# A change to a kernel

A Trainium2 kernel in raw Bass. Each change is traced through the code before it is run; then its result is given, and at the end why.

## The inputs

The reference program's inputs, by name, type and shape:

~~~text
L0_attn_x: float32 [4, 1024, 256]
L0_attn_W_qkv: float32 [768, 256]
L0_attn_W_out: float32 [256, 256]
L0_ffn_shared_w1: float32 [1024, 256]
L0_ffn_shared_b1: float32 [1024]
L0_ffn_shared_w2: float32 [256, 1024]
L0_ffn_shared_b2: float32 [256]
L0_ffn_router_w: float32 [8, 256]
L0_ffn_router_b: float32 [8]
L0_ffn_spec_w1: float32 [8, 1024, 256]
L0_ffn_spec_b1: float32 [8, 1024]
L0_ffn_spec_w2: float32 [8, 256, 1024]
L0_ffn_spec_b2: float32 [8, 256]
~~~

## The kernel

This version passes the check below. Parts that the changes do not touch are left out, as marked.

~~~python
from contextlib import ExitStack, contextmanager
import concourse.bass as bass
from concourse import mybir
F32 = mybir.dt.float32
I32 = mybir.dt.int32
HALF = mybir.dt.bfloat16
ALU = mybir.AluOpType
ACT = mybir.ActivationFunctionType
X = mybir.AxisListType.X
P = 128
B, T, D = 4, 1024, 256
N_TOK = B * T
HEADS, HD = 16, 16
BUCKET = 64
FF = 1024
EXPERTS = 8
TOP = 2
KC = D // P
FC = FF // P
TILES = N_TOK // P
BT = T // P
# ... lines 22 to 24 left out
TILE = 2 * P
SLOT_TILES = TOP * N_TOK // TILE + EXPERTS - 1
SLOTS = SLOT_TILES * TILE
SHARED = N_TOK // TILE
HEAD = 10
# ... lines 30 to 42 stand in the diff
C_TRI = C_MASK + CW
C_ONE = C_TRI + P
# ... lines 45 to 51 left out
def build(nc, xT_d, x_d, wqkv_d, wout_d, ffn_d, b1_d, b2_d, rw_d, const_d, out_d):
    with ExitStack() as ctx:
        def sb(name, shape, dt):
            return ctx.enter_context(nc.sbuf_tensor(name, shape, dt))
        def sem(name):
# ... lines 57 to 71 stand in the diff
        gate = sb("gate", [P, TOP, TILES], F32)
        slot_f = sb("slot_f", [P, TILES, TOP], F32)
        slot_i = sb("slot_i", [P, TILES, TOP], I32)
        small = sb("small", [P, 16 * TILES], F32)
        expert_f = sb("expert_f", [P, SLOT_TILES], F32)
# ... lines 77 to 89 stand in the diff
        stage = [carve("A", CHUNK) for _ in range(2)]
        wqkv = [carve("A", KC * 3 * D, HALF).rearrange("p (c n) -> p c n", c=KC) for _ in range(2)]
        wout = carve("A", KC * D).rearrange("p (c n) -> p c n", c=KC)
        xs = [carve("A", 2 * KC * P, HALF).rearrange("p (k n) -> p k n", k=2 * KC) for _ in range(2)]
        qs = carve("A", D)
        eq = [carve("A", D) for _ in range(2)]
        ek = [carve("A", D) for _ in range(2)]
        r_at = at["A"]
        vx = [carve("A", KC * CW).rearrange("p (g n) -> p g n", g=KC) for _ in range(2)]
        qT = [carve("A", D) for _ in range(2)]
        mc = [carve("A", KC * NW).rearrange("p (g n) -> p g n", g=KC) for _ in range(2)]
        attn_at = at["A"]
        attn = [carve("A", D) for _ in range(2)]
# ... lines 103 to 108 stand in the diff
        den = carve("A", HEADS)
        rden = carve("A", HEADS)
        stats = carve("A", 6)
# ... lines 112 to 115 left out
        n_te = TILES * EXPERTS
# ... lines 117 to 122 left out
        yo = [carve("B", 2 * D).rearrange("p (h n) -> p h n", h=2) for _ in range(2)]
        b2 = [carve("B", D) for _ in range(2)]
        res = [carve("B", 2 * D).rearrange("p (h n) -> p h n", h=2) for _ in range(2)]
# ... lines 126 to 141 stand in the diff
        num_ps = NUM[:, 0:KC * NW].rearrange("p (g n) -> p g n", g=KC)
        H = bank[0:4]
        Y = bank[4:6]
        TB = [b[:, :].bitcast(HALF)[:, 0:4 * P] for b in bank[6:8]]
        PRE, TOT = bank[4], bank[5]
# ... lines 147 to 153 stand in the diff
        s_qmax, s_qsub, s_mask, s_den, s_attn = sem("s_qmax"), sem("s_qsub"), sem("s_mask"), sem("s_den"), sem("s_attn")
# ... lines 155 to 169 stand in the diff
        def wait(eng, semaphore, n, alone=False):
            if not isinstance(n, int) or n > 0:
                eng.wait_ge(semaphore, n)
            if not isinstance(n, int) and (alone or eng.engine == mybir.EngineType.Pool):
                eng.sem_inc(s_passed, 1)
        def live(t, lag, n=TILES):
            return not isinstance(t, int) or 0 <= t - lag < n
        @contextmanager
        def loop(eng, start, end, by):
            with eng.Fori(0, (end - start) // by) as n:
                yield n * by + start
# ... lines 181 to 189 left out
            return (k // 2) % 2
        def loads(t, k, per, more):
# ... lines 192 to 199 stand in the diff
        def ffn_tiles(eng, tile, first=lambda tile: tile(0, 0, None)):
            first(tile)
            with loop(eng, 2, HEAD, 2) as i0:
# ... lines 203 to 214 left out
        @block.sync
        def _(sp):
# ... lines 217 to 222 stand in the diff
            sp.dma_start(stage[0], ffn_d[0]).then_inc(ld_w[0], 16)
            zero_v = slot_d.rearrange("s n -> (s n)").rearrange("(t p m) -> t p m", t=TILES, p=P)
            def step(t, k):
                if live(t, 0):
                    wait(sp, s_res, t - 3)
                    sp.dma_start(xr[k % 4], one(x_v, t)).then_inc(ld_xr[k % 4], 16)
                if k % 2 == 0 and live(t, -2) and (isinstance(t, int) or k < BT - 2):
                    wait(sp, s_xl, t)
                    src = xT_d[:, :, (t + 2) * P:(t + 4) * P] if isinstance(t, int) else \
                        xT_d[:, :, bass.ds((t + 2) * P, TILE)]
                    sp.dma_start(xT[half_of(k + 2)], src).then_inc(ld_xT[half_of(k + 2)], 16)
# ... lines 234 to 251 stand in the diff
                for k in range(BT):
                    step(t0 + k, k)
            for t in range(TILES - BT, TILES + A_LAG):
# ... lines 255 to 265 stand in the diff
            def load_rows(i, p, view, j):
                wait(sp, s_T, 2 * (i - 1))
# ... lines 268 to 274 stand in the diff
                                      min_val=0, max_val=EXPERTS - 1)
                    sp.dma_start(b2[p], b2_d[bass.ds(e, 1), :].rearrange("a n -> (a n)").partition_broadcast(P))\
                        .then_inc(ld_b2[p], 16)
# ... lines 278 to 294 stand in the diff
                p = i % 2
                load_rows(i + 2, p, ffn_slot, i + 2 - HEAD)
                store_y(i, p, y_tok, i)
                load_addend(i + 2, p, i + 2 - HEAD, None)
            with loop(sp, HEAD, TAIL - 3, 2) as i0:
                for p in range(2):
                    i = i0 + p
                    n = i0 + (p - HEAD)
# ... lines 303 to 308 stand in the diff
                    load_rows(i + 2, p, ffn_slot, i + 2 - HEAD)
                else:
# ... lines 311 to 345 stand in the diff
            terms = [(0, 0), (0, 1), (1, 0)]
            def context(u, k, r):
# ... lines 348 to 353 left out
                for g in range(KC):
                    mm = pe.matmul(ctx_ps[:, g, :], ek[k % 2][rows_, g * P:(g + 1) * P], vx[k % 2][rows_, g, :],
                                   start=(k == 0 and r == 0 and g == 0), stop=(k == BT - 1 and r == 1),
                                   skip_group_check=True)
                mm.then_inc(s_ctx, 1)
            def project(out, k, lo, hi):
                for n, (xp, wp) in enumerate(terms):
                    for c in range(KC):
                        mm = pe.matmul(out, xs[k % 2][:, xp * KC + c, :], wqkv[wp][:, c, lo:hi],
                                       start=(n == 0 and c == 0), stop=(n == len(terms) - 1 and c == KC - 1))
                return mm
            def step(t, k):
                if live(t, 1):
# ... lines 367 to 369 left out
                    for g in range(KC):
                        mm = pe.transpose(EQT[:, g * P:(g + 1) * P], eq[(k - 1) % 2][:, g * P:(g + 1) * P], ident)
                    mm.then_inc(s_eqT, 1)
                if live(t, 2):
# ... lines 374 to 377 left out
                    mm.then_inc(s_attnT, 1)
                if live(t, 4):
                    wait(pe, s_x2, t - 3)
                    wait(pe, s_lgo, t - 4)
                    for g in range(KC):
                        mm = pe.transpose(X2B[:, g * P:(g + 1) * P], x2[k % 2][:, g * P:(g + 1) * P], ident)
                    mm.then_inc(s_x2T, 1)
                if live(t, 0):
                    wait(pe, s_xl, t + 1)
# ... lines 387 to 390 left out
                if live(t, 1):
                    wait(pe, s_qTe, t)
                    wait(pe, s_attn, t - 1)
                    for r in range(2):
                        wait(pe, s_mask, 2 * (t - 1) + r + 1)
                        for g in range(KC):
                            o = g * P + BUCKET * r
                            mm = pe.matmul(num_ps[BUCKET * r:BUCKET * (r + 1), g, :],
                                           qT[(k - 1) % 2][:, o:o + BUCKET], mc[r][:, g, :], start=True, stop=True)
                    mm.then_inc(s_num, 1)
                    context(t - 1, (k - 1) % BT, 1)
                if live(t, 2):
                    wait(pe, s_aTe, t - 1)
                    wait(pe, s_res, t - 2)
                    for g in range(KC):
                        mm = pe.matmul(WO[:, 0:D], attnT[k % 2][:, g * P:(g + 1) * P], wout[:, g, :],
                                       start=(g == 0), stop=(g == KC - 1))
                    mm.then_inc(s_wo, 1)
                if live(t, 4):
                    wait(pe, s_x2Te, t - 3)
                    for g in range(KC):
                        mm = pe.matmul(X2B[:, D:D + EXPERTS], x2T[:, g * P:(g + 1) * P], rw[:, g, :],
                                       start=(g == 0), stop=(g == KC - 1))
# ... lines 414 to 420 stand in the diff
                wait(pe, ld_rows[p], 8 * (i - p) + 16)
                for h in range(2):
                    for k in range(4):
                        mm = pe.transpose(TB[h][:, k * P:(k + 1) * P], rows[p][:, h, k * P:(k + 1) * P], ident_h[:])
# ... lines 425 to 435 stand in the diff
                for f in range(FC):
# ... lines 437 to 443 stand in the diff
                wait(pe, s_yo, 2 * i)
                if ranks:
                    pe.wait_ge(s_hot, 1)
                    pe.matmul(PRE[:, 0:n_te], const[:, C_TRI:C_TRI + P], r_tmp[0], start=True, stop=True)
                    pe.matmul(TOT[:, 0:n_te], const[:, C_ONE:C_ONE + P], r_tmp[0], start=True, stop=True)\
                        .then_inc(s_rank, 1)
                if more:
                    turn(i + 1, 1 - p)
                if ranks:
                    pe.wait_ge(s_ranked, 1)
                for f in range(FC):
# ... lines 455 to 461 stand in the diff
                                           stop=(f == FC - 1 and src is hl))
                mm.then_inc(s_y, 1)
            def first(tile):
                turn(0, 0)
                pe.wait_ge(s_wl, W_CHUNKS)
                tile(0, 0, None)
                tile(1, 1, None, ranks=True)
                pe.wait_ge(s_slots, 1)
# ... lines 470 to 472 left out
        def _(act):
            def split_x(t, k):
                wait(act, ld_xT[half_of(k)], loads(t, k, 4, 1))
# ... lines 476 to 486 stand in the diff
                    wait(act, s_num, t - 2)
                    act.activation(qT[(k - 1) % 2], EQT[:, 0:D], ACT.Copy).then_inc(s_qTe, 1)
                if live(t, 2):
                    wait(act, s_attnT, t - 1)
                    wait(act, s_wo, t - 3)
                    act.activation(attnT[k % 2], ATT[:, 0:D], ACT.Copy).then_inc(s_aTe, 1)
                if live(t, 4):
                    wait(act, s_x2T, t - 3)
                    wait(act, s_lg, t - 4)
# ... lines 496 to 501 stand in the diff
                    act.activation(eq[k % 2], qs, ACT.Exp).then_inc(s_expq, 1)
                    wait(act, s_kv, t + 1)
                    wait(act, s_ctx, 2 * (t - 1))
# ... lines 505 to 517 stand in the diff
            act.activation(r_tmp[1], r_tmp[0], ACT.Exp).then_inc(s_rexp, 1)
# ... lines 519 to 529 left out
            def tile(i, p, n, more=True):
                if n is not None:
                    e = act.value_load(expert_i[0:1, n:n + 1] if isinstance(n, int) else expert_i[0:1, bass.ds(n, 1)],
                                       min_val=0, max_val=EXPERTS - 1)
                for f in range(FC):
                    wait(act, s_h, 8 * i + f + 1)
                    if f % 2 == 0:
                        wait(act, s_lo, 4 * i + f // 2 - 1)
                    bias = b1[:, EXPERTS * FC + f:EXPERTS * FC + f + 1] if n is None else b1[:, bass.ds(e * FC + f, 1)]
                    act.activation(hf[f // 2 % 2][:, f % 2 * TILE:(f % 2 + 1) * TILE], H[f % 4][:, 0:TILE],
                                   ACT.Gelu_apprx_tanh, bias=bias).then_inc(s_g, 1)
                    if f % 2 == 0 and f:
                        high(i, f // 2 - 1)
                high(i, FC // 2 - 1)
                if more:
                    evacuate(i + 1, 1 - p)
            def first(tile):
                act.wait_ge(s_lgo, TILES)
                act.wait_ge(s_wl, W_CHUNKS)
# ... lines 549 to 551 left out
                act.wait_ge(s_slots, 1)
# ... lines 553 to 555 left out
        def _(dve):
            def context_before(k, r):
                if k == 0 and r == 0:
                    dve.memset(mc[0][:, :, 0:CW], 0.0).then_inc(s_mask, 1)
                else:
                    dve.tensor_tensor(mc[r][:, :, 0:CW], ctx_ps, mask.unsqueeze(1).to_broadcast([P, KC, CW]),
                                      ALU.mult).then_inc(s_mask, 1)
# ... lines 563 to 566 left out
            def step(t, k):
                if live(t, 1):
                    wait(dve, s_ctx, 2 * (t - 1) + 1)
                    wait(dve, s_num, t - 1)
                    context_before((k - 1) % BT, 1)
# ... lines 572 to 579 stand in the diff
                    wait(dve, s_q, t + 1)
# ... lines 581 to 583 left out
                    dve.tensor_tensor(heads(qs), heads(Q[:, 0:D]), qmax.unsqueeze(2).to_broadcast([P, HEADS, HD]),
                                      ALU.subtract).then_inc(s_qsub, 1)
# ... lines 586 to 602 left out
                if live(t, 2):
                    wait(dve, s_wo, t - 1)
                    wait(dve, ld_xr[(k - 2) % 4], loads(t, k, 4, 1 if k % 4 >= 2 else 0))
                    dve.tensor_tensor(s[k % 2], WO[:, 0:D], xr[(k - 2) % 4], ALU.add).then_inc(s_res, 1)
                    wait(dve, s_res, t - 1)
                    dve.bn_stats(stats, s[k % 2]).then_inc(s_st, 1)
                    wait(dve, s_rstd, t - 3)
                    wait(dve, s_st, t - 1, alone=True)
                    dve.bn_aggr(mv[k % 2], stats).then_inc(s_mv, 1)
                if live(t, 4):
                    wait(dve, s_lg, t - 3)
                    row = logits[:, t - 4, :] if isinstance(t, int) else \
# ... lines 615 to 621 stand in the diff
            dve.tensor_copy(wqkv[0], wqkv_f).then_inc(s_r, 1)
            dve.wait_ge(s_const, 16)
            for j in range(2):
                for g in range(KC):
                    dve.tensor_scalar(mc[j][:, g, CW:NW], mask[:, P:CW], GUARD, None, ALU.mult)
# ... lines 627 to 632 stand in the diff
                done[0] += 1
                ins.then_inc(s_r, 1)
                dve.wait_ge(s_r, done[0])
# ... lines 636 to 659 left out
            def pick_second():
                pick(top2, hot2)
                dve.tensor_tensor(r_tmp[0], hot1, hot2, ALU.add).then_inc(s_hot, 1)
# ... lines 663 to 667 left out
            def place():
# ... lines 669 to 672 left out
                dve.tensor_copy(tmp, PRE[:, 0:n_te]).then_inc(s_ranked, 1)
# ... lines 674 to 700 left out
                dve.tensor_copy(expert_i[:], expert_f[:]).then_inc(s_slots, 1)
            def low(i, g):
                wait(dve, s_hh, 4 * i + g + 1)
                dve.tensor_tensor(hl[:, 2 * g:2 * g + 2].rearrange("p f n -> p (f n)"), hf[g % 2],
                                  hh[:, 2 * g:2 * g + 2].rearrange("p f n -> p (f n)"), ALU.subtract)\
                    .then_inc(s_lo, 1)
            def outputs(i, p, n, a):
# ... lines 708 to 772 stand in the diff
            def split_x(t, k):
# ... lines 774 to 789 stand in the diff
                if live(t, 3):
# ... lines 791 to 797 stand in the diff
                    wait(pool, s_rstd, t - 2)
                    pool.tensor_scalar(ve, mv[k % 2][:, 1:2], EPS, None, ALU.add).then_inc(s_ve, 1)
# ... lines 800 to 871 stand in the diff
    from concourse.bass_utils import run_bass_kernel_spmd
    a = {k: np.asarray(v) for k, v in inputs.items()}
    def chunks(m):
        return np.ascontiguousarray(m.reshape(-1, P, m.shape[1]).transpose(1, 0, 2))
    x = a["L0_attn_x"].reshape(N_TOK, D)
    w1 = np.concatenate([a["L0_ffn_spec_w1"], a["L0_ffn_shared_w1"][None]])
# ... lines 878 to 885 stand in the diff
    const[:, C_MASK:C_MASK + P] = p[:, None] // HD == p[None] // HD
    const[:, C_MASK + P:C_MASK + CW] = p[:, None] // HD == np.arange(GH)[None]
# ... lines 888 to 907 left out
~~~

## The check

Each version is built for the chip and then run in the instruction-level simulator with its race detector on. The run must end, and the outputs must be finite and agree with the reference within bounds. A version can fail by a data race, a semaphore race, a deadlock, NaN or inf, wrong values, a read of memory that it has not written, or a refusal by the build. The simulator fills memory that was never written with NaN and refuses most reads of bytes that still belong to an earlier tile. The race detector takes semaphore waits and drains, with what follows from them, as order. Queue order serves between TensorE's matmuls and transposes, except in the row-tile case below; on another engine it does not order a compute instruction's write after an earlier compute instruction's read, whatever the distance. It also counts as data races, when nothing orders them, two engines on one PSUM bank and 32-partition quadrant, reads included; two matmuls from different row tiles of one tiling mode into one bank and quadrant; and two Pool instructions in which different Q7 cores both read or both write the same 16 partitions, the cores being counted from each operand's start partition. A wait on an engine's compute instruction covers its earlier compute instructions. Most reads of SBUF or PSUM bytes last written under another tensor's name are refused, padding included.

## Change 1, to the kernel above

~~~diff
--- before.py
+++ after.py
@@ -30,13 +30,14 @@
 TAIL = HEAD + SLOT_TILES
 N_FFN = SHARED + SLOT_TILES
 EW = 2 * KC * FF
-CHUNK = 1024
-W_CHUNKS = (EXPERTS + 1) * EW // CHUNK
+ALL_W = (EXPERTS + 1) * EW
+W_CHUNKS = TILES
+CHUNK = ALL_W // W_CHUNKS
 NEG = -0.5
 EPS = 1e-5
-LN_LAG = 2
 A_LAG = 4
-SC = 2
+GROUP = 4
+GROUPS = TILES // GROUP
 GUARD = 1e-6 * HD ** 0.5
 C_ID = 0
 C_MASK = C_ID + P
@@ -57,15 +58,16 @@
             return ctx.enter_context(nc.semaphore(name))
         def sems(name, n):
             return [sem(f"{name}{i}") for i in range(n)]
-        x2_d = nc.dram_tensor("x2_rows", (N_TOK, D), F32, kind="Internal").ap()
+        res_d = nc.dram_tensor("residual_rows", (N_TOK, D), F32, kind="Internal").ap()
         tok_d = nc.dram_tensor("token_rows_split", (N_TOK, 2 * D), HALF, kind="Internal").ap()
         slot_d = nc.dram_tensor("slot_rows_split", (SLOTS, 2 * D), HALF, kind="Internal").ap()
         ytok_d = nc.dram_tensor("shared_out_rows", (N_TOK, D), F32, kind="Internal").ap()
         yslot_d = nc.dram_tensor("slot_out_rows", (SLOTS, D), F32, kind="Internal").ap()
-        W = sb("weights", [P, (EXPERTS + 1) * 2 * EW], HALF)
+        W = sb("weights", [P, 2 * ALL_W], HALF)
         const = sb("const", [P, C_N], F32)
         ident_h = sb("ident_h", [P, P], HALF)
         b1 = sb("b1", [P, (EXPERTS + 1) * FC], F32)
+        b2s = sb("b2_shared", [P, D], F32)
         rw = sb("rw", [P, KC, EXPERTS], F32)
         zero = sb("zero", [P, SLOTS * 2 * D // (TILES * P)], HALF)
         logits = sb("logits", [P, TILES, EXPERTS], F32)
@@ -77,13 +79,13 @@
         expert_i = sb("expert_i", [P, SLOT_TILES], I32)
         ident = const[:, C_ID:C_ID + P]
         mask = const[:, C_MASK:C_MASK + CW]
-        region = sb("region", [P, 12900], F32)
+        region = sb("region", [P, 13216], F32)
         at = {"A": 0, "B": 0}
         def carve(stage, cols, dt=F32):
             n = cols if dt is not HALF else cols // 2
             v = region[:, at[stage]:at[stage] + n]
             at[stage] += n
-            assert at[stage] <= 12900, at
+            assert at[stage] <= 13216, at
             return v if dt is F32 else v.bitcast(dt)
         xT = [carve("A", KC * TILE).rearrange("p (c n) -> p c n", c=KC) for _ in range(2)]
         xr = [carve("A", D) for _ in range(4)]
@@ -103,6 +105,7 @@
         attnT = [carve("A", D) for _ in range(2)]
         x2 = [carve("A", D) for _ in range(2)]
         x2s = [carve("A", 2 * D, HALF) for _ in range(2)]
+        x2b = [carve("A", D) for _ in range(2)]
         s = [carve("A", D) for _ in range(2)]
         x2T = carve("A", D)
         qmax = carve("A", HEADS)
@@ -126,16 +129,14 @@
         sc_at = at["B"]
         g1 = [carve("B", D) for _ in range(4)]
         g2 = [carve("B", D) for _ in range(4)]
-        acc = [carve("B", D) for _ in range(4)]
-        normed = [carve("B", D) for _ in range(4)]
-        b2s = carve("B", D)
+        acc = [carve("B", D) for _ in range(2 * GROUP)]
         cstats = carve("B", 6)
-        cmv = [carve("B", 2) for _ in range(4)]
-        cve = carve("B", 1)
-        crstd = [carve("B", 1) for _ in range(4)]
-        idx = [carve("B", 8).bitcast(I32) for _ in range(4)]
-        sc = [region[:, sc_at + i * SC * D:sc_at + (i + 1) * SC * D].bitcast(HALF)
-              .rearrange("p (t n) -> p t n", t=SC) for i in range(4)]
+        cmv = carve("B", 2 * GROUP * 2).rearrange("p (q n) -> p q n", n=2)
+        cve = carve("B", GROUP)
+        crstd = [carve("B", GROUP) for _ in range(2)]
+        idx = [carve("B", TOP * GROUP).bitcast(I32) for _ in range(4)]
+        sc = [region[:, sc_at + i * GROUP * D:sc_at + (i + 1) * GROUP * D].bitcast(HALF)
+              .rearrange("p (t n) -> p t n", t=GROUP) for i in range(4)]
         bank = [ctx.enter_context(nc.psum_tensor(f"bank{i}", [P, 512], F32)) for i in range(8)]
         Q, KV, EQT, CTX, NUM, ATT, WO, X2B = bank
         ctx_ps = CTX[:, 0:KC * CW].rearrange("p (g n) -> p g n", g=KC)
@@ -147,7 +148,7 @@
         s_const, s_wq, s_w0, ld_b2s = sem("s_const"), sem("s_wq"), sem("s_w0"), sem("ld_b2s")
         s_init, s_passed = sem("s_init"), sem("s_passed")
         ld_xT, ld_xr, ld_w = sems("ld_xT", 2), sems("ld_xr", 4), sems("ld_w", 2)
-        st_x2, st_rows, st_zero = sems("st_x2", 2), sems("st_rows", 2), sem("st_zero")
+        st_res, st_rows, st_zero = sems("st_res", 2), sems("st_rows", 2), sem("st_zero")
         s_q, s_kv, s_eqT, s_ctx = sem("s_q"), sem("s_kv"), sem("s_eqT"), sem("s_ctx")
         s_num, s_attnT, s_wo = sem("s_num"), sem("s_attnT"), sem("s_wo")
         s_x2T, s_lg = sem("s_x2T"), sem("s_lg")
@@ -155,15 +156,16 @@
         s_res, s_st, s_mv, s_x2, s_lgo = sem("s_res"), sem("s_st"), sem("s_mv"), sem("s_x2"), sem("s_lgo")
         s_expk, s_vc, s_expq, s_qTe = sem("s_expk"), sem("s_vc"), sem("s_expq"), sem("s_qTe")
         s_aTe, s_x2Te, s_xh, s_x2h, s_wh = sem("s_aTe"), sem("s_x2Te"), sem("s_xh"), sem("s_x2h"), sem("s_wh")
-        s_wl, s_ve, s_rstd, s_x2l, s_xl = sem("s_wl"), sem("s_ve"), sem("s_rstd"), sem("s_x2l"), sem("s_xl")
+        s_wl, s_ve, s_rstd, s_x2l, s_xl, s_x2b = (
+            sem("s_wl"), sem("s_ve"), sem("s_rstd"), sem("s_x2l"), sem("s_xl"), sem("s_x2b"))
         s_r, s_rexp, s_rsub, s_hot, s_rank, s_ranked, s_slots = (
             sem("s_r"), sem("s_rexp"), sem("s_rsub"), sem("s_hot"), sem("s_rank"), sem("s_ranked"), sem("s_slots"))
         ld_rows, ld_b2, ld_res, st_y = sems("ld_rows", 2), sems("ld_b2", 2), sems("ld_res", 2), sems("st_y", 2)
         ld_sc, st_sc = sems("ld_sc", 4), sems("st_sc", 4)
-        ld_acc, ld_g, st_out = sems("ld_acc", 4), sems("ld_g", 4), sems("st_out", 4)
+        ld_acc, ld_g, st_out = sems("ld_acc", 2 * GROUP), sems("ld_g", GROUP), sems("st_out", 2 * GROUP)
         s_T, s_h, s_y = sem("s_T"), sem("s_h"), sem("s_y")
         s_XT, s_g, s_hh = sem("s_XT"), sem("s_g"), sem("s_hh")
-        s_lo, s_ym, s_yo = sem("s_lo"), sem("s_ym"), sem("s_yo")
+        s_lo, s_yo = sem("s_lo"), sem("s_yo")
         s_idx, s_cadd, s_cst, s_cmv = sem("s_idx"), sem("s_cadd"), sem("s_cst"), sem("s_cmv")
         s_cfin, s_cve, s_crstd = sem("s_cfin"), sem("s_cve"), sem("s_crstd")
         block = ctx.enter_context(nc.Block())
@@ -192,8 +194,11 @@
             return (t - k) * (16 // per) + (k // per + more) * 16
         def one(view, i):
             return view[i] if isinstance(i, int) else view[bass.ds(i, 1)].rearrange("a p n -> p (a n)")
+        def w_part(t, part):
+            return W[:, part * ALL_W + t * CHUNK:part * ALL_W + (t + 1) * CHUNK] if isinstance(t, int) else \
+                W[:, bass.ds(t * CHUNK + part * ALL_W, CHUNK)]
         tok_v = tok_d.rearrange("(t p) n -> t p n", p=P)
-        x2_v = x2_d.rearrange("(t p) n -> t p n", p=P)
+        res_v = res_d.rearrange("(t p) n -> t p n", p=P)
         x_v = x_d.rearrange("(t p) n -> t p n", p=P)
         out_v = out_d.rearrange("(t p) n -> t p n", p=P)
         yt_v = ytok_d.rearrange("(t p) n -> t p n", p=P)
@@ -217,6 +222,8 @@
             sp.dma_start(wqkv_f, wqkv_d).then_inc(s_wq, 16)
             sp.dma_start(xT[0], xT_d[:, :, 0:TILE]).then_inc(ld_xT[0], 16)
             sp.dma_start(const[:], const_d).then_inc(s_const, 16)
+            sp.dma_start(b2s[:], b2_d[EXPERTS:EXPERTS + 1, :].rearrange("a n -> (a n)").partition_broadcast(P))\
+                .then_inc(ld_b2s, 16)
             sp.dma_start(wout, wout_d).then_inc(s_w0, 16)
             sp.dma_start(rw[:], rw_d).then_inc(s_w0, 16)
             sp.dma_start(b1[:], b1_d).then_inc(s_w0, 16)
@@ -234,18 +241,18 @@
                 if not isinstance(t, int) and k == BT - 2:
                     wait(sp, s_xl, t, alone=True)
                     sp.dma_start(xT[0], xT_d[:, :, bass.ds((t + 2) * P, TILE)]).then_inc(ld_xT[0], 16)
-                if live(t, -1, W_CHUNKS):
+                if live(t, 4):
+                    wait(sp, s_x2l, t - 3)
+                    sp.dma_start(one(tok_v, t - 4), x2s[k % 2]).then_inc(st_rows[k % 2], 16)
+                    wait(sp, s_x2b, t - 3)
+                    sp.dma_start(one(res_v, t - 4), x2b[k % 2]).then_inc(st_res[k % 2], 16)
+                if live(t, 0):
+                    if k == 0 and isinstance(t, int):
+                        sp.wait_ge(s_init, 2)
+                    sp.dma_start(one(zero_v, t), zero[:]).then_inc(st_zero, 16)
+                if live(t, -1):
                     wait(sp, s_wl, t)
                     sp.dma_start(stage[(k + 1) % 2], one(ffn_d, t + 1)).then_inc(ld_w[(k + 1) % 2], 16)
-                if live(t, 0):
-                    if k == 0 and isinstance(t, int):
-                        sp.wait_ge(s_init, 1)
-                    sp.dma_start(one(zero_v, t), zero[:]).then_inc(st_zero, 16)
-                if live(t, 4):
-                    wait(sp, s_x2, t - 3)
-                    sp.dma_start(one(x2_v, t - 4), x2[k % 2]).then_inc(st_x2[k % 2], 16)
-                    wait(sp, s_x2l, t - 3)
-                    sp.dma_start(one(tok_v, t - 4), x2s[k % 2]).then_inc(st_rows[k % 2], 16)
             for t in range(BT):
                 step(t, t)
             with loop(sp, BT, TILES - BT, BT) as t0:
@@ -255,11 +262,12 @@
                 step(t, t % BT)
             sp.wait_ge(s_lgo, TILES)
             for i in range(2):
-                sp.wait_ge(st_x2[i], 16 * TILES // 2)
+                sp.wait_ge(st_res[i], 16 * TILES // 2)
                 sp.wait_ge(st_rows[i], 16 * TILES // 2)
             def tiles_of(view):
                 return view.rearrange("(t h p) n -> t p h n", h=2, p=P)
-            ffn_tok, ffn_slot, x2_t = tiles_of(tok_d), tiles_of(slot_d), tiles_of(x2_d)
+            ffn_tok, ffn_slot, res_t = tiles_of(tok_d), tiles_of(slot_d), tiles_of(res_d)
+            sc_v = tok_d.rearrange("(g t p) n -> g p t n", t=GROUP, p=P)
             y_tok, y_slot = tiles_of(ytok_d), tiles_of(yslot_d)
             def of(view, i):
                 return view[i] if isinstance(i, int) else view[bass.ds(i, 1)].rearrange("a p h n -> p (a h) n")
@@ -268,7 +276,7 @@
                 sp.dma_start(rows[p], of(view, j)).then_inc(ld_rows[p], 16)
             def load_addend(i, p, n, j):
                 if n is None:
-                    sp.dma_start(res[j % 2 if isinstance(j, int) else p], of(x2_t, j))\
+                    sp.dma_start(res[j % 2 if isinstance(j, int) else p], of(res_t, j))\
                         .then_inc(ld_res[j % 2 if isinstance(j, int) else p], 16)
                 else:
                     e = sp.value_load(expert_i[0:1, n:n + 1] if isinstance(n, int) else expert_i[0:1, bass.ds(n, 1)],
@@ -278,17 +286,29 @@
             def store_y(i, p, view, j):
                 wait(sp, s_yo, 2 * (i + 1))
                 sp.dma_start(of(view, j), yo[p]).then_inc(st_y[p], 16)
-            sp.dma_start(b2s, b2_d[EXPERTS:EXPERTS + 1, :].rearrange("a n -> (a n)").partition_broadcast(P))\
-                .then_inc(ld_b2s, 16)
             for i in range(2):
                 load_rows(i, i, ffn_tok, i)
                 load_addend(i, i, None, i)
-            with loop(sp, 0, HEAD - 2, 2) as i0:
+            def load_sc(g):
+                wait(sp, st_sc[g % 4], 16 * TOP * GROUP * (g // 4))
+                sp.dma_start(sc[g % 4], sc_v[g]).then_inc(ld_sc[g % 4], 16)
+            def head(i, p):
+                load_rows(i + 2, p, ffn_tok, i + 2)
+                store_y(i, p, y_tok, i)
+                load_addend(i + 2, p, None, i + 2)
+            for g in range(4):
+                load_sc(g)
+            with loop(sp, 0, 4, 2) as i0:
                 for p in range(2):
-                    i = i0 + p
-                    load_rows(i + 2, p, ffn_tok, i + 2)
-                    store_y(i, p, y_tok, i)
-                    load_addend(i + 2, p, None, i + 2)
+                    head(i0 + p, p)
+            for i in range(4, HEAD - 2):
+                load_sc(i)
+                head(i, i % 2)
+            def load_acc(c):
+                i = c // 2 + (SLOT_TILES if c // 2 >= HEAD else 0)
+                wait(sp, st_y[i % 2], 16 * (i // 2 + 1))
+                wait(sp, st_out[c % (2 * GROUP)], 16 * (c // (2 * GROUP)))
+                sp.dma_start(acc[c % (2 * GROUP)], yt_v[c]).then_inc(ld_acc[c % (2 * GROUP)], 16)
             for q in range(4):
                 sp.wait_ge(st_sc[q], 16 * TOP * TILES // 4)
             for i in range(HEAD - 2, HEAD):
@@ -303,6 +323,8 @@
                     load_rows(i + 2, p, ffn_slot, n + 2)
                     store_y(i, p, y_slot, n)
                     load_addend(i + 2, p, n + 2, None)
+            for c in range(2 * GROUP):
+                load_acc(c)
             for i in range(TAIL - 3, TAIL):
                 p = i % 2
                 if i + 2 < TAIL:
@@ -311,35 +333,30 @@
                     load_rows(i + 2, p, ffn_tok, i + 2 - SLOT_TILES)
                 store_y(i, p, y_slot, i - HEAD)
                 load_addend(i + 2, p, i + 2 - HEAD if i + 2 < TAIL else None, i + 2 - SLOT_TILES)
-            def combine_io(c, q):
-                if live(c, 0):
-                    wait(sp, s_cfin, c - 3)
-                    sp.dma_start(acc[q], one(yt_v, c)).then_inc(ld_acc[q], 16)
-                if live(c, 3):
-                    o = (q - 3) % 4
-                    wait(sp, s_cfin, c - 2)
-                    sp.dma_start(one(out_v, c - 3), normed[o]).then_inc(st_out[o], 16)
-            def tail(i, p, n):
-                more = i + 2 < N_FFN
-                j = i + (2 - SLOT_TILES)
-                if more:
-                    load_rows(i + 2, p, ffn_tok, j)
-                wait(sp, st_y[1 - p], 8 * (i - p) + (16 if p else 0))
-                for q in range(4):
-                    combine_io(4 * n + q, q)
-                store_y(i, p, y_tok, i - SLOT_TILES)
-                if more:
-                    a = (p - TAIL) % 2
-                    sp.dma_start(res[a], of(x2_t, j)).then_inc(ld_res[a], 16)
-            for i in range(TAIL, N_FFN):
-                tail(i, i % 2, i - TAIL)
-            done = 4 * (N_FFN - TAIL)
+            def store_out(c):
+                wait(sp, s_cfin, c + 1)
+                sp.dma_start(out_v[c], acc[c % (2 * GROUP)]).then_inc(st_out[c % (2 * GROUP)], 16)
+            def tail(n):
+                i = TAIL + n
+                if i + 2 < N_FFN:
+                    load_rows(i + 2, i % 2, ffn_tok, i + 2 - SLOT_TILES)
+                for q in range(GROUP):
+                    if 0 < n <= GROUPS:
+                        store_out(GROUP * (n - 1) + q)
+                    if 0 < n < GROUPS - 1 and q:
+                        load_acc(GROUP * (n + 1) + q - 1)
+                if i < N_FFN:
+                    store_y(i, i % 2, y_tok, i - SLOT_TILES)
+                if i + 2 < N_FFN:
+                    sp.dma_start(res[n % 2], res_t[i + 2 - SLOT_TILES]).then_inc(ld_res[n % 2], 16)
+                if 0 < n < GROUPS - 1:
+                    load_acc(GROUP * (n + 1) + GROUP - 1)
+            for n in range(GROUPS + 1):
+                tail(n)
+            for q in range(2 * GROUP):
+                sp.wait_ge(st_out[q], 16 * TILES // (2 * GROUP))
             sp.wait_ge(st_y[0], 16 * ((N_FFN + 1) // 2))
             sp.wait_ge(st_y[1], 16 * (N_FFN // 2))
-            for c in range(done, TILES + 3):
-                combine_io(c, c % 4)
-            for q in range(4):
-                sp.wait_ge(st_out[q], 16 * TILES // 4)
             sp.wait_ge(st_zero, 16 * TILES)
         @block.tensor
         def _(pe):
@@ -414,7 +431,7 @@
                     mm.then_inc(s_lg, 1)
             pe.wait_ge(s_const, 16)
             pe.wait_ge(s_w0, 48)
-            pe.wait_ge(s_init, 2)
+            pe.wait_ge(s_init, 1)
             steps_A(pe, step)
             def turn(i, p):
                 wait(pe, s_XT, 2 * i)
@@ -425,11 +442,11 @@
                     mm.then_inc(s_T, 1)
             def tile(i, p, n, more=True, ranks=False):
                 if n is None:
-                    base = EXPERTS * 2 * EW
+                    base = EXPERTS * EW
                 else:
                     e = pe.value_load(expert_i[0:1, n:n + 1] if isinstance(n, int) else expert_i[0:1, bass.ds(n, 1)],
                                       min_val=0, max_val=EXPERTS - 1)
-                    base = pe.snap(e * (2 * EW))
+                    base = pe.snap(e * EW)
                 def weights(o, width):
                     return W[:, base + o:base + o + width] if n is None else W[:, bass.ds(base + o, width)]
                 wait(pe, s_XT, 2 * i + 2)
@@ -437,7 +454,7 @@
                     wait(pe, s_g, 8 * i + f - 3)
                     for m, (part, xpart) in enumerate(terms):
                         for c in range(KC):
-                            mm = pe.matmul(H[f % 4][:, 0:TILE], weights(part * EW + c * FF + f * P, P),
+                            mm = pe.matmul(H[f % 4][:, 0:TILE], weights(part * ALL_W + c * FF + f * P, P),
                                            XT[p][:, xpart * KC + c].rearrange("p h n -> p (h n)"),
                                            start=(m == 0 and c == 0), stop=(m == len(terms) - 1 and c == KC - 1))
                     mm.then_inc(s_h, 1)
@@ -455,7 +472,7 @@
                     if f % 2 == 0:
                         wait(pe, s_lo, 4 * i + f // 2 + 1)
                     for part, src in ((0, hh), (1, hh), (0, hl)):
-                        w2 = weights(part * EW + KC * FF + f * D, D)
+                        w2 = weights(part * ALL_W + KC * FF + f * D, D)
                         for h in range(2):
                             mm = pe.matmul(Y[h][:, 0:D], src[:, f, h * P:(h + 1) * P], w2,
                                            start=(f == 0 and part == 0 and src is hh),
@@ -476,11 +493,6 @@
                 wait(act, s_kv, t - 1)
                 act.activation(xs[k % 2][:, 0:KC, :], xT[half_of(k)][:, :, (k % 2) * P:(k % 2 + 1) * P], ACT.Copy)\
                     .then_inc(s_xh, 1)
-            def w_part(t, k, n):
-                if isinstance(t, int):
-                    o = t // 4 * (2 * EW) + t % 4 * CHUNK + n * EW
-                    return W[:, o:o + CHUNK]
-                return W[:, bass.ds((t - k) * (2 * EW // 4) + (k // 4 * (2 * EW) + k % 4 * CHUNK + n * EW), CHUNK)]
             def step(t, k):
                 if live(t, 1):
                     wait(act, s_eqT, t)
@@ -496,6 +508,10 @@
                     act.activation(x2T, X2B[:, 0:D], ACT.Copy).then_inc(s_x2Te, 1)
                 if live(t, -1):
                     split_x(t + 1, (k + 1) % BT if isinstance(t, int) else k + 1)
+                if live(t, 3):
+                    wait(act, s_x2, t - 2)
+                    wait(act, st_rows[(k + 1) % 2], loads(t, k, 2, -2 + k % 2))
+                    act.activation(x2s[(k + 1) % 2][:, 0:D], x2[(k + 1) % 2], ACT.Copy).then_inc(s_x2h, 1)
                 if live(t, 0):
                     wait(act, s_qsub, t + 1)
                     wait(act, s_eqT, t - 1)
@@ -505,13 +521,10 @@
                     act.activation(ek[k % 2], KV[:, 0:D], ACT.Exp).then_inc(s_expk, 1)
                     act.activation(vx[k % 2][:, :, 0:P], KV[:, D:2 * D].rearrange("p (g n) -> p g n", g=KC),
                                    ACT.Copy).then_inc(s_vc, 1)
-                if live(t, 3):
-                    wait(act, s_x2, t - 2)
-                    wait(act, st_rows[(k + 1) % 2], loads(t, k, 2, -2 + k % 2))
-                    act.activation(x2s[(k + 1) % 2][:, 0:D], x2[(k + 1) % 2], ACT.Copy).then_inc(s_x2h, 1)
-                wait(act, ld_w[k % 2], loads(t, k, 2, 1))
-                act.activation(w_part(t, k, 0), stage[k % 2], ACT.Copy).then_inc(s_wh, 1)
-            act.wait_ge(s_init, 2)
+                if live(t, 0):
+                    wait(act, ld_w[k % 2], loads(t, k, 2, 1))
+                    act.activation(w_part(t, 0), stage[k % 2], ACT.Copy).then_inc(s_wh, 1)
+            act.wait_ge(s_init, 1)
             split_x(0, 0)
             steps_A(act, step)
             act.wait_ge(s_rsub, 1)
@@ -572,8 +585,8 @@
                 if live(t, 3):
                     o = (k + 1) % 2
                     wait(dve, s_rstd, t - 2)
-                    wait(dve, st_x2[o], loads(t, k, 2, -2 + k % 2))
                     wait(dve, s_x2l, t - 4)
+                    wait(dve, s_x2b, t - 4)
                     wait(dve, s_x2T, t - 4)
                     dve.tensor_scalar(x2[o], s[o], mv[o][:, 0:1], rstd[o], ALU.subtract, ALU.mult).then_inc(s_x2, 1)
                 if live(t, 0):
@@ -615,7 +628,6 @@
                         logits[:, bass.ds(t - 4, 1), :].rearrange("p a e -> p (a e)")
                     dve.tensor_tensor(row, X2B[:, D:D + EXPERTS], const[:, C_RB:C_RB + EXPERTS], ALU.add)\
                         .then_inc(s_lgo, 1)
-            dve.memset(zero[:], 0.0).then_inc(s_init, 1)
             for j in range(2):
                 dve.memset(vx[j][:, :, P:CW], 1.0)
             dve.wait_ge(s_wq, 16)
@@ -627,6 +639,7 @@
             dve.tensor_copy(ident_h[:], ident)
             dve.wait_ge(s_r, 1)
             dve.tensor_tensor(wqkv[1], wqkv_f, wqkv[0], ALU.subtract).then_inc(s_init, 1)
+            dve.memset(zero[:], 0.0).then_inc(s_init, 1)
             steps_A(dve, step)
             done = [1]
             def then(ins):
@@ -708,65 +721,63 @@
                 wait(dve, s_y, i + 1)
                 wait(dve, st_y[p], 8 * (i - p))
                 if n is None:
+                    wait(dve, ld_res[a[0]], a[1])
                     for h in range(2):
-                        dve.tensor_tensor(yo[p][:, h, :], Y[h][:, 0:D], b2s, ALU.add).then_inc(s_ym, 1)
-                    m = i if isinstance(i, int) and i < HEAD else None
-                    shared = m if m is not None else i if a[1] == 0 else i - SLOT_TILES
-                    wait(dve, ld_res[a[0]], a[2])
-                    wait(dve, s_ym, 2 * shared + 2)
-                    for h in range(2):
-                        dve.tensor_tensor(yo[p][:, h, :], yo[p][:, h, :], res[a[0]][:, h, :], ALU.add).then_inc(s_yo, 1)
+                        dve.tensor_tensor(yo[p][:, h, :], Y[h][:, 0:D], res[a[0]][:, h, :], ALU.add).then_inc(s_yo, 1)
                 else:
                     wait(dve, ld_b2[p], 8 * (n - p) + 16)
                     for h in range(2):
                         dve.tensor_tensor(yo[p][:, h, :], Y[h][:, 0:D], b2[p], ALU.add).then_inc(s_yo, 1)
-            def gate_of(j, c):
-                return gate[:, j, c:c + 1] if isinstance(c, int) else gate[:, j, bass.ds(c, 1)]
-            def combine(c, q):
+            def combine(c):
+                b, q = c % (2 * GROUP), c % GROUP
                 if live(c, 0):
-                    wait(dve, ld_acc[q], 4 * (c - q) + 16)
-                    wait(dve, ld_g[q], 8 * (c - q) + 32)
-                    dve.scalar_tensor_tensor(acc[q], g1[q], gate_of(0, c), acc[q], ALU.mult, ALU.add)\
+                    wait(dve, ld_acc[b], 16 * (c // (2 * GROUP) + 1))
+                    wait(dve, ld_g[q], 32 * (c // GROUP + 1))
+                    dve.scalar_tensor_tensor(acc[b], g1[q], gate[:, 0, c:c + 1], acc[b], ALU.mult, ALU.add)\
                         .then_inc(s_cadd, 1)
+                if live(c, GROUP):
+                    o = (c - GROUP) % (2 * GROUP)
+                    wait(dve, s_crstd, c // GROUP)
+                    dve.tensor_scalar(acc[o], acc[o], cmv[:, o, 0:1], crstd[o // GROUP][:, q:q + 1],
+                                      ALU.subtract, ALU.mult).then_inc(s_cfin, 1)
+                if live(c, 0):
                     wait(dve, s_cadd, 2 * c + 1)
-                    dve.scalar_tensor_tensor(acc[q], g2[q], gate_of(1, c), acc[q], ALU.mult, ALU.add)\
+                    dve.scalar_tensor_tensor(acc[b], g2[q], gate[:, 1, c:c + 1], acc[b], ALU.mult, ALU.add)\
                         .then_inc(s_cadd, 1)
-                if live(c, LN_LAG):
-                    o = (q - LN_LAG) % 4
-                    wait(dve, s_crstd, c - LN_LAG + 1)
-                    wait(dve, st_out[o], 4 * (c - LN_LAG - o))
-                    dve.tensor_scalar(normed[o], acc[o], cmv[o][:, 0:1], crstd[o], ALU.subtract, ALU.mult)\
-                        .then_inc(s_cfin, 1)
-                if live(c, 0):
+                    if q:
+                        mean_variance(c - 1)
                     wait(dve, s_cadd, 2 * c + 2)
-                    dve.bn_stats(cstats, acc[q]).then_inc(s_cst, 1)
-                    wait(dve, s_cst, c + 1, alone=True)
-                    dve.bn_aggr(cmv[q], cstats).then_inc(s_cmv, 1)
+                    dve.bn_stats(cstats, acc[b]).then_inc(s_cst, 1)
+            def mean_variance(c):
+                wait(dve, s_cst, c + 1)
+                dve.bn_aggr(cmv[:, c % (2 * GROUP), :], cstats).then_inc(s_cmv, 1)
             def tile(i, p, n, c0=None, between=()):
                 for g in range(4):
                     low(i, g)
                     if c0 is not None:
-                        combine(c0 + g, g)
+                        combine(c0 + g)
                     if g < len(between):
                         between[g]()
                 if c0 is None:
-                    outputs(i, p, n, (p, 0, 8 * (i - p) + 16))
+                    outputs(i, p, n, (p, 8 * (i - p) + 16))
                 else:
-                    a = (p - TAIL) % 2
-                    outputs(i, p, None, (a, 1, 8 * (i - TAIL - a) + 16 * (HEAD // 2 + 1)))
+                    mean_variance(c0 + GROUP - 1)
+                    m = i - TAIL
+                    outputs(i, p, None, (m % 2, 16 * (HEAD // 2 + m // 2 + 1)))
             def first(tile):
                 dve.wait_ge(s_lgo, TILES)
                 then(dve.tensor_reduce(top1, logits[:], X, ALU.max))
                 dve.tensor_tensor(te(r_tmp[0]), logits[:], over_e(top1), ALU.subtract).then_inc(s_rsub, 1)
                 router_softmax()
-                dve.wait_ge(ld_b2s, 16)
                 tile(0, 0, None, between=(pick_first, pick_second))
                 tile(1, 1, None, between=(gates, lambda: None, lambda: None, place))
             ffn_tiles(dve, tile, first)
             for i in range(TAIL, N_FFN):
-                tile(i, i % 2, None, 4 * (i - TAIL))
-            for c in range(4 * (N_FFN - TAIL), TILES + LN_LAG):
-                combine(c, c % 4)
+                tile(i, i % 2, None, GROUP * (i - TAIL))
+            for c in range(GROUP * (N_FFN - TAIL), TILES + GROUP):
+                combine(c)
+                if c % GROUP == GROUP - 1 and live(c, 0):
+                    mean_variance(c)
         @block.gpsimd
         def _(pool):
             neg = const[:, C_NEG:C_NEG + 1]
@@ -774,16 +785,9 @@
                 wait(pool, s_xh, t + 1)
                 pool.tensor_tensor(xs[k % 2][:, KC:2 * KC, :], xT[half_of(k)][:, :, (k % 2) * P:(k % 2 + 1) * P],
                                    xs[k % 2][:, 0:KC, :], ALU.subtract).then_inc(s_xl, 1)
-            def w_part(t, k, n):
-                if isinstance(t, int):
-                    o = t // 4 * (2 * EW) + t % 4 * CHUNK + n * EW
-                    return W[:, o:o + CHUNK]
-                kk = k % BT
-                return W[:, bass.ds((t - k) * (2 * EW // 4) + ((kk // 4 - (2 if k < 0 else 0)) * (2 * EW)
-                                                               + kk % 4 * CHUNK + n * EW), CHUNK)]
             def low_weights(t, k):
                 wait(pool, s_wh, t + 1)
-                pool.tensor_tensor(w_part(t, k, 1), stage[k % 2], w_part(t, k, 0), ALU.subtract).then_inc(s_wl, 1)
+                pool.tensor_tensor(w_part(t, 1), stage[k % 2], w_part(t, 0), ALU.subtract).then_inc(s_wl, 1)
             def step(t, k):
                 if live(t, -1):
                     split_x(t + 1, (k + 1) % BT if isinstance(t, int) else k + 1)
@@ -791,7 +795,9 @@
                     o = (k + 1) % 2
                     wait(pool, s_x2h, t - 2)
                     pool.tensor_tensor(x2s[o][:, D:2 * D], x2[o], x2s[o][:, 0:D], ALU.subtract).then_inc(s_x2l, 1)
-                if live(t, 1, W_CHUNKS):
+                    wait(pool, st_res[o], loads(t, k, 2, -2 + k % 2))
+                    pool.tensor_tensor(x2b[o], x2[o], b2s[:], ALU.add).then_inc(s_x2b, 1)
+                if live(t, 1):
                     low_weights(t - 1, k - 1)
                 if live(t, 2):
                     wait(pool, s_mv, t - 1)
@@ -800,72 +806,53 @@
                     wait(pool, s_ve, t - 1)
                     wait(pool, s_x2, t - 3)
                     pool.tensor_tensor(rstd[k % 2], ve, neg, ALU.pow).then_inc(s_rstd, 1)
+            split_x(0, 0)
             pool.wait_ge(s_const, 16)
-            split_x(0, 0)
+            pool.wait_ge(ld_b2s, 16)
             steps_A(pool, step)
-            low_weights(W_CHUNKS - 1, (W_CHUNKS - 1) % BT)
-            sc_v = tok_d.rearrange("(g t p) n -> g p t n", t=SC, p=P)
-            def copy_index(n, g, j, tiles):
-                src = slot_i[:, tiles * g:tiles * (g + 1), :] if isinstance(g, int) else \
-                    slot_i[:, bass.ds(g * tiles, tiles), :]
-                pool.tensor_copy(idx[j][:, 0:TOP * tiles], src.rearrange("p t j -> p (t j)")).then_inc(s_idx, 1)
+            def copy_index(n, g, j):
+                src = slot_i[:, GROUP * g:GROUP * (g + 1), :] if isinstance(g, int) else \
+                    slot_i[:, bass.ds(g * GROUP, GROUP), :]
+                pool.tensor_copy(idx[j], src.rearrange("p t j -> p (t j)")).then_inc(s_idx, 1)
                 wait(pool, s_idx, n)
-            def load_sc(g, j):
-                src = sc_v[g] if isinstance(g, int) else sc_v[bass.ds(g, 1)].rearrange("a p t n -> p (a t) n")
-                wait(pool, st_sc[j], 16 * TOP * SC // 4 * (g - j))
-                pool.dma_start(sc[j], src).then_inc(ld_sc[j], 16)
             def scatter(g, j):
-                copy_index(g + 1, g, j, SC)
                 wait(pool, ld_sc[j], 4 * (g - j) + 16)
-                for t in range(SC):
+                copy_index(g + 1, g, j)
+                for t in range(GROUP):
                     for k in range(TOP):
-                        pool.indirect_dma_start(slot_d, bass.IndirectOffsetOnAxis(ap=idx[j][:, 2 * t + k:2 * t + k + 1], axis=0),
+                        pool.indirect_dma_start(slot_d, bass.IndirectOffsetOnAxis(ap=idx[j][:, TOP * t + k:TOP * t + k + 1], axis=0),
                                                 sc[j][:, t, :], None).then_inc(st_sc[j], 16)
             pool.wait_ge(s_slots, 1)
             pool.wait_ge(st_zero, 16 * TILES)
-            for i in range(2):
-                pool.wait_ge(st_rows[i], 16 * TILES // 2)
-                pool.wait_ge(st_x2[i], 16 * TILES // 2)
-            groups = TILES // SC
-            for j in range(4):
-                load_sc(j, j)
-            with loop(pool, 0, groups - 4, 4) as g0:
+            with loop(pool, 0, GROUPS, 4) as g0:
                 for j in range(4):
                     scatter(g0 + j, j)
-                    if j:
-                        load_sc(g0 + (j + 3), j - 1)
-                load_sc(g0 + 7, 3)
-            for g in range(groups - 4, groups):
-                scatter(g, g % 4)
             for p in range(2):
                 pool.wait_ge(st_y[p], 16 * ((TAIL + 1 - p) // 2))
             for q in range(4):
                 pool.wait_ge(st_sc[q], 16 * TOP * TILES // 4)
-            def gather(c, q, j):
-                if live(c, 0):
-                    wait(pool, s_cadd, 2 * (c - 3))
+            def gather(m, j):
+                copy_index(GROUPS + 1 + m, m, j)
+                for q in range(GROUP):
+                    c = m * GROUP + q
+                    wait(pool, s_cadd, 2 * (c - GROUP + 1))
                     for k, g in enumerate((g1, g2)):
                         pool.indirect_dma_start(g[q], None, yslot_d,
-                                                bass.IndirectOffsetOnAxis(ap=idx[j][:, 2 * q + k:2 * q + k + 1], axis=0))\
+                                                bass.IndirectOffsetOnAxis(ap=idx[j][:, TOP * q + k:TOP * q + k + 1], axis=0))\
                             .then_inc(ld_g[q], 16)
-                if live(c, LN_LAG):
-                    o = (q - LN_LAG) % 4
-                    wait(pool, s_cmv, c - LN_LAG + 1)
-                    wait(pool, s_crstd, c - LN_LAG)
-                    pool.tensor_scalar(cve, cmv[o][:, 1:2], EPS, None, ALU.add).then_inc(s_cve, 1)
-                    wait(pool, s_cve, c - LN_LAG + 1)
-                    pool.tensor_tensor(crstd[o], cve, neg, ALU.pow).then_inc(s_crstd, 1)
-            def gather4(m, j):
-                copy_index(m + (groups + 1), m, j, 4)
-                for q in range(4):
-                    gather(m * 4 + q, q, j)
-            gather4(0, 0)
-            gather4(1, 1)
-            with loop(pool, 2, TILES // 4, 2) as m0:
+            def inverse_deviation(m, j):
+                wait(pool, s_cmv, GROUP * (m + 1))
+                pool.tensor_scalar(cve, cmv[:, GROUP * j:GROUP * (j + 1), 1], EPS, None, ALU.add).then_inc(s_cve, 1)
+                wait(pool, s_cve, m + 1)
+                pool.tensor_tensor(crstd[j], cve, neg.to_broadcast([P, GROUP]), ALU.pow).then_inc(s_crstd, 1)
+            gather(0, 0)
+            gather(1, 1)
+            inverse_deviation(0, 0)
+            with loop(pool, 2, GROUPS, 2) as m0:
                 for j in range(2):
-                    gather4(m0 + j, j)
-            for c in range(TILES, TILES + LN_LAG):
-                gather(c, c % 4, 0)
+                    gather(m0 + j, j)
+                    inverse_deviation(m0 + (j - 1), 1 - j)
+            inverse_deviation(GROUPS - 1, 1)
 def kernel(**inputs):
     import numpy as np
     import concourse.bacc as bacc
@@ -878,8 +865,8 @@
     w2 = np.concatenate([a["L0_ffn_spec_w2"], a["L0_ffn_shared_w2"][None]])
     b1 = np.concatenate([a["L0_ffn_spec_b1"], a["L0_ffn_shared_b1"][None]])
     b2 = np.concatenate([a["L0_ffn_spec_b2"], a["L0_ffn_shared_b2"][None]])
-    ffn = np.concatenate([np.concatenate([chunks(u.T).reshape(P, -1), chunks(v.T).reshape(P, -1)], 1)
-                          .reshape(P, EW // CHUNK, CHUNK).transpose(1, 0, 2) for u, v in zip(w1, w2)])
+    ffn = np.concatenate([chunks(m.T).reshape(P, -1) for uv in zip(w1, w2) for m in uv], 1)\
+        .reshape(P, W_CHUNKS, CHUNK).transpose(1, 0, 2)
     p, n = np.arange(P), np.arange(EXPERTS * TILES)
     const = np.zeros((P, C_N), np.float32)
     const[:, C_ID:C_ID + P] = np.eye(P)
~~~

### Trace

**Step 1. Hunks in order.**
- Constants: `ALL_W` = 9·4096 = 36864, `W_CHUNKS` = 32, `CHUNK` = 1152 (was 1024), `GROUP` = 4, `GROUPS` = 8. `LN_LAG` and `SC` go.
- Buffers: `res_d` replaces `x2_d`, `b2s` gets its own tensor, and the region grows to 13216 columns. `x2b` is new in stage A. In B, `acc` has 8 tiles, `normed` goes, `cmv`/`crstd` are grouped, and each `sc` becomes GROUP·D = 1024 columns.
- Semaphores: `st_res`, `s_x2b` and wider `ld_acc`/`st_out` are new; `s_ym` goes.
- `w_part`: all high weights precede all low ones.
- SP: `b2s` loads early, step order changes, `load_sc` moves from Pool to SP, `load_acc` and `store_out` are new, and `tail` is rewritten.
- PE: `s_init` threshold becomes 1, and strides become EW and `ALL_W`.
- ACT: `x2s` copy moves earlier, weights are guarded by `live(t, 0)`.
- DVE: `x2` guards, memset moved, one-add outputs, grouped combine.
- Pool: `x2b`, scatter without loads, grouped gather.
- Host: `ffn` layout becomes all w1/w2 pairs side by side, cut into 32 chunks.

**Step 2. Does stage A fit?** Printed carves, in columns: xT 1024, xr 1024, stage 2304, wqkv 1536, wout 512, xs 512, qs 256, eq 512, ek 512. That makes `r_at` = 8192. The host mask gives CW = 136 (128 + 8 heads) and the guard slice gives NW = 144, so vx is 544, qT 512 and mc 576, and `attn_at` = 9824. Then attn, attnT, x2, x2s, x2b and s are 512 each (12896), x2T 256, qmax/den/rden 48, stats 6: 13206. The small rows at lines 112 to 115 are left out; two mv, one ve and two rstd would give 13213, under 13216, 12 bytes to spare. The printed part closes.

**Step 3. Do the weights agree with the host?** Row chunk t covers columns 1152t to 1152t+1151, and `w_part(t, 1)` adds 36864. Expert e starts at 4096e, w2 at +2048, and PE reads `part * ALL_W + KC * FF + f * D`. The last chunk ends at 36864. The low part ends at 73728, the width of `W`. Stage loads run t = -1's successor through 31, and ACT consumes t = 0..31. At t = 32 Pool does `low_weights(31, ...)`. Consistent.

**Step 4. Initialisation.** PE and ACT wait `s_init` ≥ 1, now the completion of the wqkv subtraction, which covers earlier DVE work. SP waits for 2, the memset of `zero`. Each count has one meaning on one ordered engine.

**Step 5. Is x2 overwritten while read?** At t, DVE writes x2[(t-3)%2], last used for row t-5. It waits `s_x2l` t-4 and `s_x2b` t-4, Pool's reads of row t-5, and `s_x2T` t-4 for PE. ACT's copy precedes `s_x2l`. No DMA reads x2 now. For `x2b`, Pool waits `st_res[o]` with `loads(t, k, 2, -2 + k % 2)`: t=5 gives (2-2+1)·16 = 16, the store of row 0, before row 2 reuses slot 0. Pool waited for `ld_b2s` before reading `b2s`. Ordered.

**Step 6. Where does the enlarged sc lie, and when is it first written?** B must be summed up to `sc_at`. Lines 117 to 122 are left out, but shapes in use give rows 1024, XT 1024, hf 1024, hh 1024 and hl 1024. With yo 1024, b2 512 and res 1024 that is 7680. Then `sc[0]` = 7680..8703, `sc[1]` = 8704..9727, `sc[2]` = 9728..10751, `sc[3]` = 10752..11775. Four of them span exactly g1, g2 and acc (4096 columns), which fits the layout.

The first writes are on SP: `for g in range(4): load_sc(g)`. Their wait on `st_sc` is for 0, so it vanishes. The only gates before are `s_lgo` ≥ 32 and the `st_res`/`st_rows` totals, all end-of-stage-A events. The old Pool loads stood after `pool.wait_ge(s_slots, 1)`. That wait is no longer in front of the loads.

**Step 7. Who else owns those columns between `s_lgo` and `s_slots`?** The router does. After `dve.wait_ge(s_lgo, TILES)` DVE writes `r_tmp[0]`, ACT reads it and writes `r_tmp[1]` with Exp, PE reads `r_tmp[0]` for `PRE`/`TOT`, and DVE reads on in `place()` before `s_slots`. The definition of `r_tmp` is among the omitted lines. `r_at` is saved right after ek and its name and position point to the router temporaries. `wqkv_f` cannot be there, since vx and mc are filled before it is last read. The temporaries must also avoid the buffers of FFN tiles 0 and 1, which run meanwhile, so a place above 7680 is what the design needs; the old `r_at` was 7936. With n_te = 256, `r_tmp[0]` = 8192..8447, inside `sc[0]`, and the next ones reach into `sc[1]`.

Does anything order them? SP's DMA waits for `s_lgo`, as does DVE. From there no edge runs from SP to DVE or back. The scatter's wait on `s_slots` is on Pool, so it does not hold back SP's first four `load_sc` calls. The `s_lgo` wait cannot cover router instructions that follow it. The DMA of token rows into `sc[0]` and DVE's subtract into `r_tmp[0]` are two unordered writes of the same bytes. PE's `s_hot` matmul read is equally exposed.

**Step 8. Combine and tail.** `load_acc(0..7)` follows SP's waits on all `st_sc`, so acc is free of scatter reads. At n=1, `store_out(0)` precedes `load_acc(8)`, which waits `st_out[0]` ≥ 16. For c=24, i = 12+39 = 51 and the wait on `st_y[1]` is 416 = 26 stores, met by the store issued at n=2. For c=30, i=54, stored at n=5, loaded at n=6. DVE's combine(31) lets `store_out(27)` pass at n=7, and n=8 ends with cfin 32. No cycle appears.

**Step 9. Pool groups.** Each sc slot gets 8 scatters, 128 counts; group 4 waits `ld_sc` 32, and SP's reload waited 128. `gather` for c waits 2(c-3) of `s_cadd`, both reads of c-4. `inverse_deviation(m)` waits 4(m+1) of `s_cmv`; DVE waits `s_crstd` m+1 at row 4(m+1). These close.

**Step 10. Weighing.** Weights, x2, tail and combine hold up. The serious fault is the early `load_sc` into columns the router still uses, with no wait between. It would be met as soon as the router starts, on every schedule, as a data race; wrong routing would be only a later consequence. The remaining doubt is the hidden definition of `r_tmp`. The forecast is a data race.

Verdict before the run: it fails with a data race (chance of passing: 17 in 100).

### Result

The version failed with a data race.

~~~text
RaceCondition: Single-core race (core 0)
WRITE(region) without proper synchronization with prior op READ(region) which is Activation instruction #289, but this WRITE is only synchronized with Activation instructions through #288. The current op is SDMA packets on HWDGE queue of SP (qSPDynamicHW) engines 0,1,2,3,4,5,6,7,8,9,10,11,12,13,14,15 (#186 on engine 0).
Prior Instruction I-4775 : ACT Activation wait:S[s_rsub]>=1 out=[dt.float32@region_set+8448:[[13216, 128], [1, 256]]] in=[dt.float32@region_set+8192:[[13216, 128], [1, 256]], 0, 1, 0] func=ActivationFunctionType.Exp  update:S[s_rexp]++1
Current Instruction I-497 :  SP DMACopy out=[dt.bfloat16@region_set+15360:[[26432, 128], [512, 4], [1, 512]]] in=[dt.bfloat16@token_rows_split_set:[[512, 128], [65536, 4], [1, 512]]] queue=qSPDynamicHW mode=Copy oob_is_err=True cce_op=AluOpType.bypass single_packet=False ant_dge_precooked=True  update:S[ld_sc0]+=16
~~~

## Trying a fix

Step 7 found this: SP's I-497 (`ld_sc0`) writes `sc[0]`, F32 columns 7680 on, across 8192 and 8448 of ACT's I-4775. `s_slots` must precede `load_sc`. Separately, `bn_stats` of c may overwrite `cstats` under `bn_aggr` of c-1; `s_cadd` cannot cover it, so `s_cmv` must.

~~~diff
--- before.py
+++ after.py
@@ -297,4 +297,5 @@
                 store_y(i, p, y_tok, i)
                 load_addend(i + 2, p, None, i + 2)
+            sp.wait_ge(s_slots, 1)
             for g in range(4):
                 load_sc(g)
@@ -748,4 +749,5 @@
                         mean_variance(c - 1)
                     wait(dve, s_cadd, 2 * c + 2)
+                    wait(dve, s_cmv, c)
                     dve.bn_stats(cstats, acc[b]).then_inc(s_cst, 1)
             def mean_variance(c):
~~~

`s_slots` follows the router's use of `region`. The new risk is a deadlock, because rows of tile 2 now load after it; but PE issues `s_rank` before `turn(2, 0)`, and DVE's `place` runs before the outputs of tile 1, so the printed order closes. The `s_cmv` wait asks for c, which `bn_aggr` of row c-1 supplies. Left-out router lines and a further hidden fault remain the doubts; a pass is likely. Chance of passing: 77 in 100.

The patched version passed the check.

The pass confirms `sp.wait_ge(s_slots, 1)` as a cure in the simulator; no chip ran it. It over-orders: `head(0)` and `head(1)` queue behind it, and the early token loads are given up; the wait and the four `load_sc` calls could stand together after `head(1)`. No run tested `wait(dve, s_cmv, c)` alone, so no message reports that race; the printed code has it by the check's rule for rows with q above 0, where no wait puts `bn_stats` of row c after the read by `bn_aggr` of row c-1. "`s_cadd` cannot cover it" is false for rows with q = 0, whose adds follow `mean_variance`.

## Why change 1 failed

A DMA may overwrite a reused buffer only when waits or drains, with what follows from them, order it after every compute use of the old contents. The check's race rule, which takes semaphore waits as order, decides it. `s_lgo` and the `st_res`/`st_rows` totals end stage A, and the router starts after `s_lgo`. Before the change, `pool.wait_ge(s_slots, 1)` stood before every `load_sc`.

A chip would likely be harmed too (not run). The Trainium skill's architecture page calls unsynchronised access to the same memory by independent engines a real hazard, and here token rows could replace router values that are still needed.

The trace in hindsight. Step 7 decided it, with the column sum of step 6. One statement in step 7 is false: "From there no edge runs from SP to DVE or back". Edges exist: DVE waits `ld_res` in `outputs`, and SP waits `s_yo` in `store_y`. None puts the router's accesses before the first four `load_sc` calls, so the finding stands.

Step 7's place for `r_tmp` rested on left-out lines and on the name `r_at`; the message settles it. Step 6's shapes for rows, XT, hf, hh and hl also rested on left-out lines; the message's output offset confirms their sum. Step 2's last seven columns stay inferred, though the build got past its assert. Step 8 did not look at the reuse of `cstats`, so the statement in step 10 that the combine holds up is also false by the check's rule: for rows with q above 0, `bn_stats` writes `cstats` with no wait that covers the earlier read by `bn_aggr`. The patched version orders it, though no run shows a failure from it.

To carry over. When a DMA moves to another queue and leaves a semaphore wait behind, add up the columns of its destination and list every later user of the overlaid buffers. An end-of-stage wait does not cover temporaries written after that stage.
